# A change to a kernel

A Trainium2 kernel in raw Bass. Each change is traced through the code before it is run; then its result is given, and at the end why.

## The inputs

From the reference program:

~~~python
kernel_name = 'mk_gnn_ffn_d2_gnn_r16_6e0166'
~~~

The reference program's inputs, by name, type and shape:

~~~text
x: float32 [6250, 256]
src: int32 [100000]
dst: int32 [100000]
edge_attr_64: float32 [100000, 64]
edge_weight: float32 [100000]
L0_gnn_w_self: float32 [256, 256]
L0_gnn_w_neigh: float32 [256, 256]
L0_ffn_sW1: float32 [256, 256]
L0_ffn_sb1: float32 [256]
L0_ffn_sW2: float32 [256, 128]
L0_ffn_sb2: float32 [128]
L0_ffn_sW3: float32 [128, 256]
L0_ffn_sb3: float32 [256]
L0_ffn_eW1: float32 [4, 256, 128]
L0_ffn_eb1: float32 [4, 128]
L0_ffn_eW2: float32 [4, 128, 64]
L0_ffn_eb2: float32 [4, 64]
L0_ffn_eW3: float32 [4, 64, 256]
L0_ffn_eb3: float32 [4, 256]
L0_ffn_gW: float32 [256, 4]
L0_ffn_gb: float32 [4]
L1_gnn_u: float32 [64, 128]
L1_gnn_W1: float32 [448, 512]
L1_gnn_b1: float32 [512]
L1_gnn_W2: float32 [512, 256]
L1_gnn_b2: float32 [256]
L1_ffn_Wg: float32 [8, 256]
L1_ffn_bg: float32 [8]
L1_ffn_W1: float32 [8, 1024, 256]
L1_ffn_b1: float32 [8, 1024]
L1_ffn_W2: float32 [8, 256, 1024]
L1_ffn_b2: float32 [8, 256]
~~~

## The kernel

This version passes the check below. Parts that the changes do not touch are left out, as marked.

~~~python
import concourse.bass as bass
from concourse import mybir
from contextlib import ExitStack
import itertools
import math
P = 128
D = 256
N = 6250
NT = -(-N // P)
NP = NT * P
G = 7
NG = NT // G
E = 100000
RUN = 4
# ... lines 15 to 19 left out
SLOTS = 7
ITS = RUNS // SLOTS
assert ITS * SLOTS == RUNS
# ... lines 23 to 28 left out
assert QC * QJ == NC
# ... lines 30 to 39 left out
assert NI_A % 8 == 0 and FIRST % 8 == 0 and UNTIL % 8 == 0
assert RUNS + NT - 1 <= NI_A <= NI4
# ... lines 42 to 46 left out
assert ITS4 * STEP4 + HALF4 == NL and max(ITEMS4) <= IJ * P
assert COUNT_ITS * SLOTS + 1 == NT + 1
assert COUNT_ITS * SLOTS + NT + 1 - SLOTS <= FIRST
NRANK = RANKS * (UNTIL - FIRST) // 8
assert NRANK >= NT + 1
EA = 64
ER = EA + 2
RING = 8
assert NC + P <= 2 * 512
NX = 8
HX = 1024
# ... lines 58 to 67 stand in the diff
ARENA = 27160
LN_EPS = 1e-5
f32 = mybir.dt.float32
i32 = mybir.dt.int32
bf16 = mybir.dt.bfloat16
ALU = mybir.AluOpType
ACT = mybir.ActivationFunctionType
AX = mybir.AxisListType
ds = bass.ds
class Room:
    def __init__(self, whole, at, end):
        self.whole, self.at, self.end = whole, at, end
    def take(self, shape, dt):
        n = math.prod(shape[1:])
        assert self.at + n <= self.end, (shape, self.at, self.end)
# ... lines 83 to 90 left out
    def __init__(self, engine, sem, base=0):
        self.engine, self.sem, self.base, self.n = engine, sem, base, 0
# ... lines 93 to 101 left out
assert sum(CHAINS, ()) == tuple(range(G))
XN_PARTS = (range(0, 4), range(4, G))
assert NB % 5 == 0
# ... lines 105 to 112 left out
assert QUARTERS == 4 and QUARTERS * SC * NG == NC and 4 * SC // EACH == 28
assert NC % (2 * SC) == 0 and SC % EACH == 0 and 2 * SC % (TURNS * EACH) == 0
def build(nc, a, out):
# ... lines 116 to 120 left out
    def sem(name):
        return ctx.enter_context(nc.semaphore(name))
    def dram(name, shape, dt=f32):
        return nc.dram_tensor(name, shape, dt, kind="Internal").ap()
    with ctx:
        xn_d = dram("xn_rows", [NP, D])
        edges_d = dram("sorted_edges", [EP, ER])
        item_d = dram("item_rows", [2, NL], i32)
        xd_d = dram("dispatched", [NX * CAP + SPARE * P, ED])
        degrees_d = dram("degrees_moved", [NB, P])
        hx_d = dram("hidden_parts", [NG * P, 4 * G * P])
        psum = ctx.enter_context(nc.psum_tensor("psum", [P, 8, 512], f32))
        ident = sb("ident", [P, P])
# ... lines 134 to 145 left out
        pos_i = sb("pos_i", [P, NC], i32, early)
        front = sb("front", [P, 5 * NC], f32, early)
        stage = front[:, 0:2 * SC * ER].rearrange("p (h c f) -> p h c f", h=2, c=SC)
        assert 2 * SC * ER <= 5 * NC
        s_att = [sem(f"attributes_loaded{h}") for h in range(2)]
        s_sca = [sem(f"scattered{turn}") for turn in range(TURNS)]
        s_const = sem("constants")
# ... lines 153 to 175 left out
        def alone(engine):
            engine.sem_inc(s_turn, 1)
# ... lines 178 to 204 left out
        if True:
            it_src = sb("it_src", [P, NC], i32, ph)
            dst_c = sb("dst_c", [P, NC], f32, ph)
            w_c = sb("w_c", [P, NC], f32, ph)
            rows = sb("rows", [P, SLOTS * RUN, D], f32, ph)
# ... lines 210 to 212 left out
            raw_i = shared[0:QC, 3 * QJ * P:5 * QJ * P].bitcast(i32).rearrange("p (n j e) -> p n j e", n=2, j=QJ)
            idx = sb("idx", [P, SLOTS * RUN], i32, ph)
            tile_b0 = sb("tile_b0", [P, NI4 + AHEAD], f32, ph)
            row_i = sb("row_i", [1, 4, NI4 + AHEAD], i32, ph)
            row4_i = sb("row4_i", [1, 2, NL], i32, ph)
            iota_i = sb("iota_i", [P, P], i32, ph)
            dst_i = front[:, 0 * NC:1 * NC].bitcast(i32)
            src_i = front[:, 1 * NC:2 * NC].bitcast(i32)
# ... lines 221 to 226 left out
            thr_i = sb("thr_i", [P, NB + 2], i32, ph)
            item_i = sb("item_i", [P, IJ], i32, ph)
# ... lines 229 to 232 left out
            st_i = sb("st_i", [P, NB + 1], i32, ph)
            up_i = sb("up_i", [P, NB + 1], i32, ph)
            c0_i = sb("c0_i", [P, NB + 1], i32, ph)
            c1_i = sb("c1_i", [P, NB + 1], i32, ph)
# ... lines 237 to 245 left out
            sev_i = sb("sev_i", [P, IJ], i32, ph)
            sev_q = sb("sev_q", [P, IJ], i32, ph)
            base = sb("base", [P, len(SEGMENTS), NRANK], f32, ph)
            bnum = sb("bnum", [P, NRANK], f32, ph)
            bnum_i = sb("bnum_i", [P, NRANK], i32, ph)
# ... lines 251 to 253 left out
            zero = sb("zero", [P, ED], f32, ph)
# ... lines 255 to 271 left out
            with nc.Block() as block:
# ... lines 273 to 295 left out
                def _(pool):
# ... lines 297 to 321 left out
                    def gathers(it, first):
                        for u in range(SLOTS):
# ... lines 324 to 330 left out
                            for c in range(u * RUN, (u + 1) * RUN):
                                pool.indirect_dma_start(
                                    out=rows[:, c, :], out_offset=None, in_=xn_d,
                                    in_offset=bass.IndirectOffsetOnAxis(ap=idx[:, c:c + 1], axis=0)).then_inc(s_gat[u], 16)
# ... lines 335 to 340 left out
                    for c in range(BEGUN):
# ... lines 342 to 344 left out
                        pool.indirect_dma_start(
                            out=edges_d, out_offset=bass.IndirectOffsetOnAxis(ap=pos_i[:, c:c + 1], axis=0),
                            in_=stage[:, 0, c, :], in_offset=None).then_inc(s_sca[batch % TURNS], 16)
                @block.scalar
                def _(act):
                    act.wait_ge(s_own, 2)
                    act.wait_ge(s_const, 7)
                    act.dma_start(xd_d[NX * CAP:NX * CAP + SPARE * P, :].rearrange("(r p) d -> p r d", p=P),
                                  zero[:, :].unsqueeze(1).to_broadcast([P, SPARE, ED])).then_inc(s_xdz, 16)
                    act.dma_start(out["y"][NP:NP + P, :], zero[:, 0:D]).then_inc(s_xdz, 16)
                    def deviation(g):
                        act.wait_ge(s_var, g + 1)
                        nc.scalar.activation(sd[:, :], mv[:, :, 1], ACT.Sqrt, bias=eps[:, :]).then_inc(s_sd, 1)
                    def normalised(g):
# ... lines 359 to 361 left out
                        for k in XN_PARTS[0]:
                            t = g * G + k
                            nc.scalar.activation(xn_st[:, k, :], xr[:, t, :], ACT.Identity,
                                                 bias=nmr[:, t:t + 1], scale=rstd[:, t:t + 1]).then_inc(s_xn[0], 1)
# ... lines 366 to 371 left out
                    def indices(part, first):
                        c0, c1 = IDX_PARTS[part] * RUN, IDX_PARTS[part + 1] * RUN
                        nc.scalar.activation(idx[:, c0:c1], it_src[:, ds(first + c0, c1 - c0)], ACT.Copy).then_inc(s_idx, 1)
# ... lines 375 to 381 left out
                    def source_count(b):
                        act.wait_ge(s_const, 1)
# ... lines 384 to 391 left out
                    def weigh(it, u):
                        act.wait_ge(s_const, 1)
# ... lines 394 to 413 left out
                def _(dve):
# ... lines 415 to 418 left out
                    dve.wait_ge(s_const, 11)
# ... lines 420 to 435 left out
                    def columns(n, to):
                        for h, (j0, j1) in enumerate(COL_PARTS):
                            dve.wait_ge(s_et, 2 * n + h + 1)
                            here = psum[:, 2 * n + h, 0:(j1 - j0) * QC]
                            if n == 0:
                                last = nc.vector.tensor_scalar(to[:, j0 * QC:j1 * QC], here, float(NP - 1), None, ALU.min)
                            else:
                                last = nc.vector.tensor_copy(to[:, j0 * QC:j1 * QC], here)
                            last.then_inc(s_ec, 1)
# ... lines 445 to 594 left out
                    with dve.Fori(FIRST // RING, UNTIL // RING) as it:
                        def ranks(r):
# ... lines 597 to 606 left out
                            nc.vector.copy_predicated(pos[:, :], mask.bitcast(i32), rank[:, :]).then_inc(s_rank, 1)
# ... lines 608 to 619 left out
                def _(pe):
                    pe.sem_inc(s_mm, RING)
                    pe.wait_ge(s_const, 11)
                    def columns(n):
                        for h, (j0, j1) in enumerate(COL_PARTS):
                            for j in range(j0, j1):
                                last = nc.tensor.transpose(psum[:, 2 * n + h, (j - j0) * QC:(j - j0 + 1) * QC], raw_f[:, n, j, :], ident[0:QC, 0:QC])
                            last.then_inc(s_et, 1)
# ... lines 628 to 686 left out
        flat = acc[:, :, :].rearrange("p b d -> p (b d)")
# ... lines 688 to 690 left out
        if True:
# ... lines 692 to 727 left out
            def columns(c):
                return slice(CHAINS[c][0] * P, (CHAINS[c][-1] + 1) * P)
# ... lines 730 to 744 left out
            fw2 = sb("fw2", [P, NX, HX // P, D], f32, weights)
            fb1 = sb("fb1", [P, NX, HX // P], f32, weights)
# ... lines 747 to 820 left out
            with nc.Block() as block:
# ... lines 822 to 872 left out
                def _(pool):
# ... lines 874 to 884 left out
                    for c in range(BEGUN, NC):
# ... lines 886 to 892 left out
                        pool.indirect_dma_start(
                            out=edges_d, out_offset=bass.IndirectOffsetOnAxis(ap=pos_i[:, c:c + 1], axis=0),
                            in_=stage[:, q % 2, c % SC, :], in_offset=None).then_inc(s_sca[turn], 16)
# ... lines 896 to 904 left out
                def _(act):
                    act.wait_ge(s_w3, 16 * 18)
                    act.wait_ge(s_c3, 7)
                    def xn_rows(c, g):
# ... lines 909 to 911 left out
                        for k in CHAINS[c]:
                            t = g * G + k
                            nc.scalar.activation(xs[:, k, :], xr[:, t, :], ACT.Identity,
                                                 bias=nmr[:, t:t + 1], scale=rstd[:, t:t + 1]).then_inc(s_xs, 1)
# ... lines 916 to 923 left out
                    def deviation3(c, g):
                        act.wait_ge(s_v3, nth(c, g) + 1)
                        nc.scalar.activation(ln["sd"][:, span(c)], ln["mv"][:, span(c), 1], ACT.Sqrt, bias=eps[:, :]).then_inc(s_sd3, 1)
                    def ffn_rows(c, g):
# ... lines 928 to 930 left out
                        for k in CHAINS[c]:
                            last = nc.scalar.activation(yr[:, k, :], xr[:, g * G + k, :], ACT.Identity,
                                                        bias=ln["nmr"][:, k:k + 1], scale=ln["rstd"][:, k:k + 1])
                        last.then_inc(s_y, 1)
                    def ffn(c, g):
# ... lines 936 to 940 left out
                        for m in range(6):
# ... lines 942 to 945 left out
                            nc.scalar.activation(h1[:, m, columns(c)], psum[:, 4 * c + m % 3, 0:w], ACT.Relu, bias=b1[:, m:m + 1]).then_inc(s_h1c, 1)
                        for m in range(3):
                            act.wait_ge(s_h2, nth(c, g) * 3 + m + 1)
                            nc.scalar.activation(h2[:, m, columns(c)], psum[:, 4 * c + m, 0:w], ACT.Relu, bias=b2[:, m:m + 1]).then_inc(s_h2c, 1)
                    def deviation4(c, g):
                        act.wait_ge(s_v6, nth(c, g) + 1)
                        nc.scalar.activation(ln["sd"][:, span(c)], ln["mv"][:, span(c), 1], ACT.Sqrt, bias=eps[:, :]).then_inc(s_sd6, 1)
                    def first_rows(c, g):
                        act.wait_ge(s_ln6, nth(c, g) + 1)
                        act.wait_ge(s_t2, 2 * nth(c, g) + 2)
                        for k in CHAINS[c]:
                            last = nc.scalar.activation(yr[:, k, :], xr[:, g * G + k, :], ACT.Identity,
                                                        bias=ln["nmr"][:, k:k + 1], scale=ln["rstd"][:, k:k + 1])
                        last.then_inc(s_a5, 1)
                    def part_out(c, g):
                        w = len(CHAINS[c]) * P
                        for m in range(4):
                            act.wait_ge(s_h5, nth(c, g) * 4 + m + 1)
                            nc.scalar.activation(h1[:, m, columns(c)], psum[:, 4 * c + m % 2, 0:w], ACT.Copy).then_inc(s_hc5, 1)
                        act.wait_ge(s_hc5, nth(c, g) * 4 + 4)
                        act.dma_start(hx_d[g * P:(g + 1) * P, :].rearrange("p (m n) -> p m n", m=4)[:, :, columns(c)],
                                      h1[:, 0:4, columns(c)]).then_inc(s_hxo[c], 16)
# ... lines 968 to 1000 left out
                    act.dma_start(tile_bi[:, :], item_d[0:1, :].partition_broadcast(P).squeeze(1)).then_inc(s_rst, 16)
# ... lines 1002 to 1025 left out
                def _(pe):
                    pe.wait_ge(s_w3, 16 * 18)
                    pe.wait_ge(s_c3, 7)
                    def gnn(c, g):
                        n = len(CHAINS[c])
                        def transposes(i):
# ... lines 1032 to 1035 left out
                            for j in range(4):
                                rows = xs[:, k, j * P:(j + 1) * P] if j < 2 else acc[:, g * G + k, (j - 2) * P:(j - 1) * P]
# ... lines 1038 to 1060 left out
                    def ffn(c, g):
# ... lines 1062 to 1095 left out
                        for q in range(2):
                            pe.wait_ge(s_h2c, nth(c, g) * 3 + q + 1)
                            nc.tensor.matmul(psum[:, b + q, 0:w], pair[:, q, :], cfT[0:4, columns(c)], start=True, stop=True).then_inc(s_gbr, 1)
# ... lines 1099 to 1106 left out
                    def part(c, g):
                        w, b = len(CHAINS[c]) * P, 4 * c
                        pe.wait_ge(s_a5, nth(c, g) + 1)
                        turn(c, 0, s_t5)
                        pe.wait_ge(s_tc5, 2 * nth(c, g) + 2)
                        for m in range(4):
                            if m >= 2:
                                pe.wait_ge(s_hc5, nth(c, g) * 4 + m - 1)
                            for j in range(2):
                                last = nc.tensor.matmul(psum[:, b + m % 2, 0:w], gw1[:, j, m, :], yT[:, j, columns(c)], start=j == 0, stop=j == 1)
                            last.then_inc(s_h5, 1)
                    for g in range(NG + 1):
# ... lines 1119 to 1126 left out
                        if g:
                            part(1, g - 1)
# ... lines 1129 to 1137 left out
                    with pe.Fori(0, ITS4) as it:
# ... lines 1139 to 1143 left out
                    nc.tensor.transpose(psum[:, HALF4, 0:NB], degrees[:, :], ident[0:NB, 0:NB]).then_inc(s_deg, 1)
                @block.vector
                def _(dve):
# ... lines 1147 to 1197 left out
                    def gates(c, g):
# ... lines 1199 to 1216 left out
                        nc.vector.tensor_copy(cfT[:, columns(c)], psum[0:5, 4 * c + 3, 0:w]).then_inc(s_cTc, 1)
                        for q in range(2):
                            dve.wait_ge(s_gbr, nth(c, g) * 2 + q + 1)
                            dve.wait_ge(s_h2c, nth(c, g) * 3 + q + 2)
                            here = h2[:, 1 + q, columns(c)]
# ... lines 1222 to 1276 left out
                    def onehots(it, u):
                        dve.wait_ge(s_row4[u], it * 16 + 16)
                        dve.wait_ge(s_prd, STEP4 - RING + it * STEP4 + u + 1)
                        nc.vector.scalar_tensor_tensor(
                            hot4[:, u % RING, :, :], iota4.unsqueeze(1).to_broadcast([P, RUN, P]), tile_b[:, ds(it * STEP4 + u, 1)],
                            rows4[:, u, :, EA + 1:EA + 2].bitcast(i32).to_broadcast([P, RUN, P]), ALU.add, ALU.is_equal).then_inc(s_one, 1)
                    for u in range(HALF4):
                        onehots(0, u)
                    def add(it, u, tile):
                        dve.wait_ge(s_prd, STEP4 + it * STEP4 + u + 1)
                        dve.wait_ge(s_add, RING + it * STEP4 + u)
                        there = aggT[:, ds(tile, 1), :].squeeze(1)
                        nc.vector.tensor_tensor(there, there, psum[0:EA + 1, bank4(u), 0:P], ALU.add).then_inc(s_add, 1)
                    def tiles_of(first):
                        return nc.values_load_multi_w_load_instructions(
                            items4[0:1, ds(first, HALF4)], [mybir.EngineType.DVE], min_val=0, max_val=NB - 1,
                            skip_runtime_bounds_check_because="a tile's number is a count of at most NB - 1 buckets")[1]
                    with dve.Fori(0, ITS4) as it:
# ... lines 1295 to 1318 left out
        if True:
            def part(whole, first, *shape):
                n = math.prod(shape)
                names = "abc"[:len(shape)]
                return whole[:, first:first + n].rearrange(f"p ({' '.join(names)}) -> p {' '.join(names)}",
                                                           **dict(zip(names[1:], shape[1:])))
            flat = sums[:, :, :].rearrange("p b n -> p (b n)")
            fb2 = part(flat, 0, NX, D)
            zero8 = flat[:, NX * D:NX * D + ED]
            ge8 = part(flat[0:1, :], NX * D + ED, NTAB, NX)
            after = itertools.accumulate([NX * D + ED + NTAB * NX, NTAB, NTAB, NTAB, NTAB] + [NX] * 6 + [2 * (NX + 1), NX + 1, NX, 2 * NX]
                                         + [2 * (NX + 1)] * 2 + [4 * (NX + 1)])
            off_f, row_b = part(flat[0:1, :], next(after), NTAB), part(flat[0:1, :], next(after), NTAB)
            etab, rtab = part(flat[0:1, :], next(after), NTAB).bitcast(i32), part(flat[0:1, :], next(after), NTAB).bitcast(i32)
            part_f, pad_f, nb_f = part(flat, next(after), NX), part(flat, next(after), NX), part(flat, next(after), NX)
            pad_i, nb_i, nb_s = (part(flat, first, NX).bitcast(i32) for first in itertools.islice(after, 3))
            end8, used8 = part(flat, next(after), 2, NX + 1), part(flat, next(after), NX + 1)
            more8, jump8 = part(flat, next(after), NX), part(flat, next(after), 2, NX)
            early, meta = part(flat, next(after), 2, 1 + NX), part(flat, next(after), 2, 1 + NX)
# ... lines 1338 to 1346 stand in the diff
            wide_xT = xr[:, 0:2, :]
            wide_hT = xr[:, 2:2 + HX // P, :]
            wide_w = xr[:, 6 + HX // P:6 + HX // P + 4 * HX // D, :].rearrange("p (u c m) d -> p u c (m d)", u=2, c=2)
            wide_y = xr[:, 2 + HX // P:6 + HX // P, :].rearrange("p (u h) d -> p u h d", u=2)
            s_in = [sem(f"block_loaded{u}") for u in range(2)]
            s_wn = [sem(f"block_weights_loaded{u}") for u in range(2)]
# ... lines 1353 to 1361 stand in the diff
            s_yb = sem("block_rows")
            s_meta = sem("block_tokens_copied")
            s_yw = sem("block_rows_weighted")
            s_yo = sem("block_summed")
            M = HX // P
            TURNED = NWIDE + 1
            LOADED = (NWIDE + 2) // 2 * 32
            HALF_M = M // 2 * NWIDE
            ADDED = 2 * NWIDE
            NARROW = NWIDE + 2
            LAST = NX * CAP + (SPARE - 1) * P
# ... lines 1373 to 1384 left out
            with nc.Block() as block:
                @block.sync
                def _(sp):
                    def second_weights(e):
                        sp.dma_start(fw2[:, e, :, :], a["f_W2"][e].rearrange("(m p) n -> p m n", p=P)).then_inc(s_w7, 16)
# ... lines 1390 to 1397 left out
                    with nc.allow_non_contiguous_dma(reason="the experts' biases by hidden unit"):
                        sp.dma_start(fb1[:, :, :], a["f_b1"].rearrange("e (m p) -> p e m", p=P)).then_inc(s_w7, 16)
# ... lines 1400 to 1402 left out
                    sp.dma_start(fb2, a["f_b2"].partition_broadcast(P)).then_inc(s_w7, 16)
# ... lines 1404 to 1406 left out
                    def expert(j):
                        return sp.value_load(etab[0:1, ds(j, 1)], min_val=0, max_val=NX - 1)
                    def weights_of(e, u, signal):
                        sp.dma_start(wide_w[:, u, :, :], a["f_W1"][ds(e, 1), :, :].squeeze(0).rearrange("(c p) n -> p c n", p=P)).then_inc(signal, 16)
                    def load_wide(j, u):
                        first = sp.value_load(rtab[0:1, ds(j, 1)], min_val=0, max_val=LAST - P)
                        sp.dma_start(wide_x[:, u, :, :], xd_d[ds(first, W), :].rearrange("(p h) d -> p h d", h=2)).then_inc(s_in[u], 16)
                    for u in range(2):
                        weights_of(expert(u), u, s_in[u])
# ... lines 1416 to 1418 left out
                    with sp.Fori(0, NWIDE // 2 - 1) as it:
                        for u in range(2):
                            j = it * 2 + u + 2
                            e = expert(j)
                            sp.wait_ge(s_xc, j)
                            load_wide(j, u)
                            weights_of(e, u, s_in[u])
                    sp.wait_ge(s_pad, 16 * NX)
                    def load_narrow(j, u):
                        first = sp.value_load(rtab[0:1, ds(j + NARROW, 1)], min_val=0, max_val=LAST)
                        sp.dma_start(xb[:, u, :], xd_d[ds(first, P), :]).then_inc(s_in[u], 16)
                    for u in range(2):
                        sp.wait_ge(s_in[u], 16 * NWIDE)
                        sp.sem_inc(s_in[u], 32)
                        load_narrow(u, u)
# ... lines 1434 to 1451 stand in the diff
                    pool.iota(run_i[:, :], pattern=[[CAP, NX]], base=-1, channel_multiplier=0).then_inc(s_c5, 1)
                    pool.iota(token[:, :], pattern=[[P, NT]], base=0, channel_multiplier=1).then_inc(s_c5, 1)
                    pool.iota(off_i[:, 0:NWIDE + 2], pattern=[[W, NWIDE + 2]], base=0, channel_multiplier=0).then_inc(s_c5, 1)
                    pool.iota(off_i[:, NWIDE + 2:NTAB], pattern=[[P, NBLK + 2]], base=0, channel_multiplier=0).then_inc(s_c5, 1)
                    pool.iota(part_i[:, :], pattern=[[0, NX]], base=0, channel_multiplier=1).then_inc(s_c5, 1)
                    def dispatch(g):
                        pool.wait_ge(s_pl7, g + 1)
                        for k in range(G):
                            for n in range(2):
                                pool.indirect_dma_start(
                                    out=xd_d, out_offset=bass.IndirectOffsetOnAxis(ap=id6[:, g % 3, n, k:k + 1], axis=0),
                                    in_=xs6[:, g % 3, k, :], in_offset=None).then_inc(s_dp[k], 16)
# ... lines 1464 to 1472 left out
                    pool.iota(zero8[:, D:D + 1].bitcast(i32), pattern=[[0, 1]], base=NP, channel_multiplier=1).then_inc(s_c5, 1)
# ... lines 1474 to 1476 left out
                    for e in range(NX):
                        pool.indirect_dma_start(out=xd_d, out_offset=bass.IndirectOffsetOnAxis(ap=pad_i[:, e:e + 1], axis=0),
                                                in_=zero8, in_offset=None).then_inc(s_pad, 16)
# ... lines 1480 to 1483 left out
                    def wide_tokens(j, u):
                        pool.wait_ge(s_xc, j + 1)
                        alone(pool)
                        pool.tensor_copy(wide_meta[:, u, :, :], wide_early[:, u, :, :]).then_inc(s_meta, 1)
                    wide_tokens(0, 0)
                    with pool.Fori(0, NWIDE // 2) as it:
                        for u in range(2):
                            j = it * 2 + u
                            wide_tokens(j + 1, 1 - u)
                            for h in range(2):
                                pool.wait_ge(s_yw, j * 2 + h + 1)
                                alone(pool)
                                pool.indirect_dma_start(
                                    out=out["y"], out_offset=bass.IndirectOffsetOnAxis(ap=wide_meta[:, u, h, 0:1].bitcast(i32), axis=0),
                                    in_=wide_y[:, u, h, :], in_offset=None, compute_op=ALU.add).then_inc(s_yo, 16)
                            pool.wait_ge(s_yo, (j + 1) * 32)
                    def tokens(j, u):
# ... lines 1501 to 1518 stand in the diff
                    def deviation(ln, g, s_v, s_sd):
                        act.wait_ge(s_v, PHASES + g + 1)
                        nc.scalar.activation(ln["sd"][:, :], ln["mv"][:, :, 1], ACT.Sqrt, bias=eps[:, :]).then_inc(s_sd, 1)
                    def node_rows(g):
                        for k in range(G):
                            t = g * G + k
                            last = nc.scalar.activation(spread[:, k, :], ident[:, :], ACT.Copy, scale=rcount[:, ds(t, 1)])
                        last.then_inc(s_a5, 1)
                    def hidden(g):
                        for q in range(8):
                            m, (c0, c1) = q % 4, HALVES[q // 4]
                            act.wait_ge(s_hadd, g * 8 + q + 1)
                            nc.scalar.activation(h5[:, m, c0:c1], h5[:, m, c0:c1], ACT.Relu,
                                                 bias=hbias[:, m:m + 1]).then_inc(s_hc5, 1)
                    def gate_rows(g):
# ... lines 1534 to 1536 left out
                        for k in range(G):
                            nc.scalar.activation(xs6[:, g % 3, k, 0:D], xr[:, ds(g * G + k, 1), :].squeeze(1), ACT.Identity,
                                                 bias=ln6["nmr"][:, k:k + 1], scale=ln6["rstd"][:, k:k + 1]).then_inc(s_y6, 1)
# ... lines 1540 to 1542 left out
                    def gate_columns(g):
                        for k in range(G):
                            act.wait_ge(s_t6, g * G + k + 1)
                            nc.scalar.activation(yT5[:, k % 2, :, :],
                                                 psum[:, k % 2, 0:2 * P].rearrange("p (c n) -> p c n", c=2), ACT.Copy).then_inc(s_tc6, 1)
# ... lines 1548 to 1550 left out
                    hidden(0)
                    act.wait_ge(s_t5, PHASES * 2 + 4)
                    node_rows(2)
                    for g in range(1, NG):
                        deviation(ln6, g - 1, s_v6, s_sd6)
                        gate_rows(g - 1)
                        hidden(g)
# ... lines 1558 to 1571 left out
                    act.sem_inc(s_yb, 1)
                    with act.Fori(0, NWIDE // 2) as it:
                        for u in range(2):
                            j = it * 2 + u
                            e = act.value_load(etab[0:1, ds(j, 1)], min_val=0, max_val=NX - 1)
                            for m in (0, 4):
                                act.wait_ge(s_const, 1)
                                act.wait_ge(s_m1, j * M + m + 2)
                                for i in range(2):
                                    nc.scalar.activation(wide_hT[:, m + i, :], psum[:, 1 + m // 2, i * W:(i + 1) * W], ACT.Relu,
                                                         bias=fb1[:, ds(e, 1), m + i]).then_inc(s_hta, 1)
                            act.wait_ge(s_meta, j + 1)
                            for h in range(2):
                                act.wait_ge(s_const, 1)
# ... lines 1586 to 1611 stand in the diff
                    for m in range(4):
                        last = nc.tensor.matmul(psum[:, 0, m:m + 1], gw1u[:, m, :], u0[:, :], start=True, stop=True)
                    last.then_inc(s_u5, 1)
                    def reciprocals(g):
                        pe.wait_ge(s_a5, PHASES + g + 1)
                        for n, (c0, c1) in enumerate(HALVES):
                            nc.tensor.matmul(psum[0:EA, n, 0:c1 - c0], ones[:, 0:EA], spread[:, c0 // P:c1 // P, :].rearrange("p k n -> p (k n)"),
                                             start=True, stop=True).then_inc(s_t5, 1)
                    def hidden(g):
                        pe.wait_ge(s_tc5, PHASES * 2 + g * 2 + 2)
                        pe.wait_ge(s_x3, g * G)
                        for q in range(8):
                            m, (c0, c1) = q % 4, HALVES[q // 4]
                            if q >= 4:
                                pe.wait_ge(s_hadd, g * 8 + q - 3)
                            mean = aggT[0:EA, ds(g * G + c0 // P, (c1 - c0) // P), :].rearrange("p k n -> p (k n)")
                            nc.tensor.matmul(psum[:, 4 + q % 4, 0:c1 - c0], gw1e[:, m, :], mean, start=True, stop=True).then_inc(s_h5, 1)
# ... lines 1629 to 1642 left out
                    def turn(g, k):
# ... lines 1644 to 1646 left out
                        for c in range(2):
                            last = nc.tensor.transpose(psum[:, k % 2, c * P:(c + 1) * P], xs6[:, g % 3, k, c * P:(c + 1) * P], ident[:, :])
# ... lines 1649 to 1660 left out
                    hidden(0)
# ... lines 1662 to 1664 left out
                    for g in range(1, NG):
                        hidden(g)
# ... lines 1667 to 1688 left out
                    def expert(j):
                        return pe.value_load(etab[0:1, ds(j, 1)], min_val=0, max_val=NX - 1)
                    def wide_transpose(j, u, n):
                        pe.wait_ge(s_in[u], n)
                        if not isinstance(j, int):
                            pe.wait_ge(s_xc, j)
                        for c in range(2):
                            for h in range(2):
                                last = nc.tensor.transpose(psum[:, 0, c * W + h * P:c * W + (h + 1) * P],
                                                           wide_x[:, u, h, c * P:(c + 1) * P], ident[:, :])
# ... lines 1699 to 1701 left out
                    with pe.Fori(0, NWIDE // 2) as it:
                        for u in range(2):
                            j = it * 2 + u
                            e = expert(j)
                            pe.wait_ge(s_xc, j + 1)
                            for m in range(M):
                                for c in range(2):
                                    last = nc.tensor.matmul(psum[:, 1 + m // 2, m % 2 * W:(m % 2 + 1) * W],
                                                            wide_w[:, u, c, m * P:(m + 1) * P], wide_xT[:, c, :],
                                                            start=c == 0, stop=c == 1)
                                last.then_inc(s_m1, 1)
                            wide_transpose(j + 1, 1 - u, it * 32 + 32 + u * 32)
                            for h in range(2):
                                for m in range(M):
                                    if h == 0 and m % 2 == 0:
                                        pe.wait_ge((s_hta, s_htd)[m // 2 % 2], j * (M // 2) + m // 4 * 2 + 2)
                                    if h == 0 and m == 0:
                                        pe.wait_ge(s_yb, j * 2 + 1)
                                    last = nc.tensor.matmul(psum[:, 5 + h, 0:D], wide_hT[:, m, h * P:(h + 1) * P],
                                                            fw2[:, ds(e, 1), m, :].squeeze(1), start=m == 0, stop=m == M - 1)
                                last.then_inc(s_m2, 1)
                    def transpose_x(j, u, n):
                        pe.wait_ge(s_in[u], n + LOADED)
                        pe.wait_ge(s_xc, j + TURNED)
                        for c in range(2):
                            last = nc.tensor.transpose(psum[:, 0, c * P:(c + 1) * P], xb[:, u, c * P:(c + 1) * P], ident[:, :])
                        last.then_inc(s_xt, 1)
# ... lines 1729 to 1760 stand in the diff
                    dve.wait_ge(s_c5, NG + 6)
                    own.add(nc.vector.tensor_copy(rev5[:, :], rev5_i[:, :]))
                    own.add(nc.vector.tensor_copy(run0[:, :], run_i[:, :]))
                    own.add(nc.vector.tensor_copy(run6[:, :], run_i[:, :]))
                    dve.wait_ge(s_u5, 1)
                    nc.vector.tensor_tensor(hbias[:, :], psum[:, 0, 0:4], gb1[:, :], ALU.add).then_inc(s_gl6, 1)
                    def node_columns(g):
                        for n, (c0, c1) in enumerate(HALVES):
                            dve.wait_ge(s_t5, PHASES * 2 + g * 2 + n + 1)
                            mean = aggT[0:EA, ds(g * G + c0 // P, (c1 - c0) // P), :]
# ... lines 1771 to 1777 left out
                    def statistics(g, k):
                        dve.wait_ge(s_x3, g * G + k + 1)
                        last = nc.vector.bn_stats(ln6["stats"][:, k, :], xr[:, ds(g * G + k, 1), :].squeeze(1))
                        if k == G - 1:
                            own.add(last)
                    def node_sums(g, ks):
                        for k in ks:
                            dve.wait_ge(s_o5, g * G + k + 1)
                            x = xr[:, ds(g * G + k, 1), :].squeeze(1)
# ... lines 1787 to 1801 left out
                    def gates(g):
# ... lines 1803 to 1810 left out
                        own.add(nc.vector.tensor_copy(xs6[:, g % 3, :, D].bitcast(i32), token[:, ds(g * G, G)]))
# ... lines 1812 to 1816 left out
                        own.add(nc.vector.tensor_tensor(xs6[:, g % 3, :, D + 1:ED], gt5["sc"][:, :, :], gt5["sc2"][:, :, :], ALU.add))
# ... lines 1818 to 1856 left out
                    nc.vector.memset(zero8[:, D + 1:ED], 0.0).then_inc(s_n7, 1)
# ... lines 1858 to 1873 left out
                    own.add(nc.vector.tensor_scalar(end8[:, 0, 1:NX + 1], jump8[:, 0, :], float(NWIDE), float(W), ALU.min, ALU.mult))
# ... lines 1875 to 1890 left out
                    def kinds():
                        return ((0, 0, NWIDE + 2), (1, NWIDE + 2, NTAB))
# ... lines 1893 to 1898 left out
                    own.add(nc.vector.tensor_copy(etab[:, :], row_b[:, :]))
# ... lines 1900 to 1904 left out
                    own.add(nc.vector.tensor_scalar(off_f[:, NWIDE + 2:NTAB], off_f[:, NWIDE + 2:NTAB], used8[0:1, 0:1], None, ALU.add))
# ... lines 1906 to 1913 left out
                    def wide_columns(j, u):
                        dve.wait_ge(s_xt, j + 1)
                        if not isinstance(j, int):
                            dve.wait_ge(s_meta, j)
                        nc.vector.tensor_copy(wide_early[:, u, :, :], wide_x[:, u, :, D:ED])
                        nc.vector.tensor_copy(wide_xT[:, :, :].rearrange("p c n -> p (c n)"), psum[:, 0, :]).then_inc(s_xc, 1)
                    wide_columns(0, 0)
                    with dve.Fori(0, NWIDE // 2) as it:
                        for u in range(2):
                            j = it * 2 + u
                            e = dve.value_load(etab[0:1, ds(j, 1)], min_val=0, max_val=NX - 1)
                            for m in (2, 6):
                                dve.wait_ge(s_m1, j * M + m + 2)
                                for i in range(2):
                                    nc.vector.tensor_scalar(wide_hT[:, m + i, :], psum[:, 1 + m // 2, i * W:(i + 1) * W], fb1[:, ds(e, 1), m + i],
                                                            0.0, ALU.add, ALU.max).then_inc(s_htd, 1)
                            wide_columns(j + 1, 1 - u)
                            dve.wait_ge(s_meta, j + 1)
                            for h in range(2):
                                dve.wait_ge(s_m2, j * 2 + h + 1)
                                nc.vector.tensor_tensor(wide_y[:, u, h, :], psum[:, 5 + h, 0:D], fb2[:, ds(e, 1), :].squeeze(1),
                                                        ALU.add).then_inc(s_yb, 1)
                    def columns(j, u):
                        dve.wait_ge(s_xt, j + 1 + TURNED)
                        if not isinstance(j, int):
# ... lines 1939 to 1964 stand in the diff
    from concourse import mybir as _mybir
    from concourse.bass_utils import run_bass_kernel_spmd as _run
    given = {name: _np.asarray(v) for name, v in inputs.items()}
    arrays = {
        "x": _np.pad(given["x"], ((0, NP - N), (0, 0))),
        "src": _np.pad(given["src"], (0, EP - E), constant_values=PAD_KEY),
        "dst": _np.pad(given["dst"], (0, EP - E), constant_values=PAD_KEY),
        "w": _np.pad(given["edge_weight"], (0, EP - E)),
        "attr": _np.concatenate([_np.pad(given["edge_attr_64"], ((0, EP - E), (0, 0))), _np.ones((EP, 1), _np.float32),
                                 _np.pad(given["src"], (0, EP - E), constant_values=PAD_KEY).astype(_np.int32).view(_np.float32)[:, None]], axis=1),
# ... lines 1975 to 1996 left out
~~~

## The check

Each version is built for the chip and then run in the instruction-level simulator with its race detector on. The run must end, and the outputs must be finite and agree with the reference within bounds. A version can fail by a data race, a semaphore race, a deadlock, NaN or inf, wrong values, a read of memory that it has not written, or a refusal by the build. The simulator fills memory that was never written with NaN and refuses most reads of bytes that still belong to an earlier tile. The race detector takes semaphore waits and drains, with what follows from them, as order. Queue order serves between TensorE's matmuls and transposes, except in the row-tile case below; on another engine it does not order a compute instruction's write after an earlier compute instruction's read, whatever the distance. It also counts as data races, when nothing orders them, two engines on one PSUM bank and 32-partition quadrant, reads included; two matmuls from different row tiles of one tiling mode into one bank and quadrant; and two Pool instructions in which different Q7 cores both read or both write the same 16 partitions, the cores being counted from each operand's start partition. A wait on an engine's compute instruction covers its earlier compute instructions. Most reads of SBUF or PSUM bytes last written under another tensor's name are refused, padding included.

## Change 1, to the kernel above

~~~diff
--- before.py
+++ after.py
@@ -58,10 +58,9 @@
 W = 2 * P
 NWIDE = -(-(2 * NP - NX * (W - 1)) // W)
 NBLK = (2 * NP - NWIDE * W + NX * (P - 1)) // P
-NBLK += NBLK % 2
 NTAB = NWIDE + 2 + NBLK + 2
 SPARE = NBLK + 2 - (2 * NP - NWIDE * W) // P
-assert NWIDE % 2 == 0 and SPARE * P >= 2 * W and W == D
+assert NWIDE % 2 == 0 and NBLK % 2 == 1 and SPARE * P >= 2 * W and W == D
 CAP = NP + P
 ED = D + 1 + NX
 assert NG % 2 == 1
@@ -1338,9 +1337,8 @@
             wide_early, wide_meta = part(flat, next(after), 2, 2, 1 + NX), part(flat, next(after), 2, 2, 1 + NX)
             flat = hx5[:, :, :].rearrange("p m n -> p (m n)")
             xb = part(flat, 0, 2, ED)
-            hs = flat[:, 2 * ED:2 * ED + HX]
-            hT = part(flat, 2 * ED + HX, HX // P, P)
-            yb = part(flat, 2 * ED + 2 * HX, 2, D)
+            hT = part(flat, 2 * ED, HX // P, P)
+            yb = part(flat, 2 * ED + HX, 2, D)
             flat = h5[:, :, :].rearrange("p m n -> p (m n)")
             xbT = part(flat, 0, 2, 2, P)
             wide_x = part(flat, 4 * P, 2, 2, ED)
@@ -1353,9 +1351,6 @@
             s_xt = sem("block_transposed")
             s_xc = sem("block_columns")
             s_m1 = sem("block_hidden_products")
-            s_hsa = sem("block_hidden_half_a")
-            s_hsd = sem("block_hidden_half_d")
-            s_ht = sem("block_hidden_transposed")
             s_hta = sem("block_relu_a")
             s_htd = sem("block_relu_d")
             s_m2 = sem("block_products")
@@ -1434,18 +1429,17 @@
                         e = expert(NARROW + u)
                         sp.wait_ge(s_xc, NWIDE + u)
                         weights_of(e, u, s_wn[u])
-                    with sp.Fori(0, NBLK // 2) as it:
+                    def next_narrow(j, u):
+                        e = expert(j + 2 + NARROW)
+                        sp.wait_ge(s_xc, j + 1 + TURNED)
+                        load_narrow(j + 2, u)
+                        sp.wait_ge(s_m1, (j + 1) * M + M * NWIDE)
+                        weights_of(e, u, s_wn[u])
+                    with sp.Fori(0, NBLK // 2 - 1) as it:
                         for u in range(2):
-                            j = it * 2 + u
-                            e = expert(j + 2 + NARROW)
-                            sp.wait_ge(s_xc, j + 1 + TURNED)
-                            load_narrow(j + 2, u)
-                            sp.wait_ge(s_m1, j * 2 + 2 + M * NWIDE)
-                            weights_of(e, u, s_wn[u])
+                            next_narrow(it * 2 + u, u)
+                    next_narrow(NBLK - 3, 0)
                     sp.wait_ge(s_yo, 16 * (ADDED + NBLK))
-                    for u in range(2):
-                        sp.wait_ge(s_in[u], LOADED + 16 * (NBLK // 2 + 1))
-                        sp.wait_ge(s_wn[u], 16 * (NBLK // 2 + 1))
                 @block.gpsimd
                 def _(pool):
                     pool.iota(rev5_i[:, :], pattern=[[-1, NX]], base=NX, channel_multiplier=0).then_inc(s_c5, 1)
@@ -1501,18 +1495,19 @@
                         pool.wait_ge(s_xc, j + 1 + TURNED)
                         alone(pool)
                         pool.tensor_copy(meta[:, u, :], early[:, u, :]).then_inc(s_meta, 1)
-                    for u in range(2):
-                        tokens(u, u)
+                    tokens(0, 0)
+                    def narrow_sums(j, u, landed):
+                        pool.wait_ge(s_yw, j + 1 + ADDED)
+                        alone(pool)
+                        pool.indirect_dma_start(
+                            out=out["y"], out_offset=bass.IndirectOffsetOnAxis(ap=meta[:, u, 0:1].bitcast(i32), axis=0),
+                            in_=yb[:, u, :], in_offset=None, compute_op=ALU.add).then_inc(s_yo, 16)
+                        pool.wait_ge(s_yo, landed + 16 * ADDED)
                     with pool.Fori(0, NBLK // 2) as it:
                         for u in range(2):
-                            j = it * 2 + u
-                            pool.wait_ge(s_yw, j + 1 + ADDED)
-                            alone(pool)
-                            pool.indirect_dma_start(
-                                out=out["y"], out_offset=bass.IndirectOffsetOnAxis(ap=meta[:, u, 0:1].bitcast(i32), axis=0),
-                                in_=yb[:, u, :], in_offset=None, compute_op=ALU.add).then_inc(s_yo, 16)
-                            pool.wait_ge(s_yo, it * 32 + u * 16 + 16 + 16 * ADDED)
-                            tokens(j + 2, u)
+                            tokens(it * 2 + u + 1, 1 - u)
+                            narrow_sums(it * 2 + u, u, it * 32 + u * 16 + 16)
+                    narrow_sums(NBLK - 1, 0, NBLK * 16)
                 @block.scalar
                 def _(act):
                     act.wait_ge(s_w3, 16 * (18 + 8))
@@ -1586,26 +1581,22 @@
                                 act.wait_ge(s_yb, j * 2 + h + 2)
                                 nc.scalar.activation(wide_y[:, u, h, :], wide_y[:, u, h, :], ACT.Copy,
                                                      scale=wide_meta[:, u, h, ds(e + 1, 1)]).then_inc(s_yw, 1)
-                    def copy_hidden(j):
-                        act.wait_ge(s_m1, 2 * j + 1 + M * NWIDE)
-                        nc.scalar.activation(hs[:, 0:512], psum[:, 1, :], ACT.Copy).then_inc(s_hsa, 1)
-                    copy_hidden(0)
+                    def narrow(j, u):
+                        e = act.value_load(etab[0:1, ds(j + NARROW, 1)], min_val=0, max_val=NX - 1)
+                        for m in (0, 4):
+                            act.wait_ge(s_const, 1)
+                            act.wait_ge(s_m1, j * M + m + 2 + M * NWIDE)
+                            for i in range(2):
+                                nc.scalar.activation(hT[:, m + i, :], psum[:, 1 + m // 2, i * P:(i + 1) * P], ACT.Relu,
+                                                     bias=fb1[:, ds(e, 1), m + i]).then_inc(s_hta, 1)
+                        act.wait_ge(s_yb, j + 2 + ADDED)
+                        act.wait_ge(s_const, 1)
+                        act.wait_ge(s_meta, j + 1 + TURNED)
+                        nc.scalar.activation(yb[:, u, :], yb[:, u, :], ACT.Copy, scale=meta[:, u, ds(e + 1, 1)]).then_inc(s_yw, 1)
                     with act.Fori(0, NBLK // 2) as it:
                         for u in range(2):
-                            j = it * 2 + u
-                            e = act.value_load(etab[0:1, ds(j + NARROW, 1)], min_val=0, max_val=NX - 1)
-                            act.wait_ge(s_ht, 2 * j + 1)
-                            act.wait_ge(s_const, 1)
-                            act.wait_ge(s_m2, j + ADDED)
-                            for m in range(4):
-                                nc.scalar.activation(hT[:, m, :], psum[:, 3, m * P:(m + 1) * P], ACT.Relu,
-                                                     bias=fb1[:, ds(e, 1), m]).then_inc(s_hta, 1)
-                            act.wait_ge(s_ht, 2 * j + 2)
-                            copy_hidden(j + 1)
-                            act.wait_ge(s_yb, j + 2 + ADDED)
-                            act.wait_ge(s_const, 1)
-                            act.wait_ge(s_meta, j + 1 + TURNED)
-                            nc.scalar.activation(yb[:, u, :], yb[:, u, :], ACT.Copy, scale=meta[:, u, ds(e + 1, 1)]).then_inc(s_yw, 1)
+                            narrow(it * 2 + u, u)
+                    narrow(NBLK - 1, 0)
                 @block.tensor
                 def _(pe):
                     pe.wait_ge(s_w3, 16 * (18 + 8))
@@ -1729,32 +1720,30 @@
                     def hidden(j, u, n):
                         pe.wait_ge(s_xc, j + 1 + TURNED)
                         pe.wait_ge(s_wn[u], n)
-                        for half in range(2):
+                        for m in range(M):
                             for c in range(2):
-                                last = nc.tensor.matmul(psum[:, 1 + half, :], xbT[:, u, c, :],
-                                                        wide_w[:, u, c, half * 512:(half + 1) * 512], start=c == 0, stop=c == 1)
+                                last = nc.tensor.matmul(psum[:, 1 + m // 2, m % 2 * P:(m % 2 + 1) * P],
+                                                        wide_w[:, u, c, m * P:(m + 1) * P], xbT[:, u, c, :], start=c == 0, stop=c == 1)
                             last.then_inc(s_m1, 1)
+                    def rows(j, u, e):
+                        for m in range(M):
+                            if m % 2 == 0:
+                                pe.wait_ge((s_hta, s_htd)[m // 2 % 2], j * (M // 2) + m // 4 * 2 + 2 + HALF_M)
+                            if m == 0:
+                                pe.wait_ge(s_yb, j + ADDED)
+                            last = nc.tensor.matmul(psum[:, 5 + u, 0:D], hT[:, m, :], fw2[:, ds(e, 1), m, :].squeeze(1), start=m == 0, stop=m == M - 1)
+                        last.then_inc(s_m2, 1)
                     transpose_x(0, 0, 16)
-                    transpose_x(1, 1, 16)
-                    hidden(0, 0, 16)
                     with pe.Fori(0, NBLK // 2) as it:
                         for u in range(2):
                             j = it * 2 + u
-                            pe.wait_ge(s_hsa, j + 1)
-                            pe.wait_ge(s_hsd, j + 1)
-                            for m in range(M):
-                                last = nc.tensor.transpose(psum[:, 3 + m // 4, m % 4 * P:(m % 4 + 1) * P], hs[:, m * P:(m + 1) * P], ident[:, :])
-                                if m % 4 == 3:
-                                    last.then_inc(s_ht, 1)
-                            transpose_x(j + 2, u, it * 16 + 32)
-                            hidden(j + 1, 1 - u, it * 16 + 16 + u * 16)
                             now = expert(j + NARROW)
-                            pe.wait_ge(s_hta, j * 4 + 4 + HALF_M)
-                            pe.wait_ge(s_htd, j * 4 + 4 + HALF_M)
-                            pe.wait_ge(s_yb, j + 1 + ADDED)
-                            for m in range(M):
-                                last = nc.tensor.matmul(psum[:, 5, 0:D], hT[:, m, :], fw2[:, ds(now, 1), m, :].squeeze(1), start=m == 0, stop=m == M - 1)
-                            last.then_inc(s_m2, 1)
+                            hidden(j, u, it * 16 + 16)
+                            transpose_x(j + 1, 1 - u, it * 16 + 16 + u * 16)
+                            rows(j, u, now)
+                    now = expert(NBLK - 1 + NARROW)
+                    hidden(NBLK - 1, 0, NBLK // 2 * 16 + 16)
+                    rows(NBLK - 1, 0, now)
                 @block.vector
                 def _(dve):
                     own = Chain(dve, s_own5)
@@ -1939,26 +1928,23 @@
                             dve.wait_ge(s_meta, j - 1 + TURNED)
                         nc.vector.tensor_copy(early[:, u, :], xb[:, u, D:ED])
                         nc.vector.tensor_copy(xbT[:, u, :, :].rearrange("p c n -> p (c n)"), psum[:, 0, 0:2 * P]).then_inc(s_xc, 1)
-                    def copy_hidden(j):
-                        dve.wait_ge(s_m1, 2 * j + 2 + M * NWIDE)
-                        nc.vector.tensor_copy(hs[:, 512:1024], psum[:, 2, :]).then_inc(s_hsd, 1)
                     columns(0, 0)
-                    columns(1, 1)
-                    copy_hidden(0)
+                    def narrow(j, u, more=True):
+                        e = dve.value_load(etab[0:1, ds(j + NARROW, 1)], min_val=0, max_val=NX - 1)
+                        for m in (2, 6):
+                            dve.wait_ge(s_m1, j * M + m + 2 + M * NWIDE)
+                            for i in range(2):
+                                nc.vector.tensor_scalar(hT[:, m + i, :], psum[:, 1 + m // 2, i * P:(i + 1) * P],
+                                                        fb1[:, ds(e, 1), m + i], 0.0, ALU.add, ALU.max).then_inc(s_htd, 1)
+                        if more:
+                            columns(j + 1, 1 - u)
+                        dve.wait_ge(s_meta, j + 1 + TURNED)
+                        dve.wait_ge(s_m2, j + 1 + ADDED)
+                        nc.vector.tensor_tensor(yb[:, u, :], psum[:, 5 + u, 0:D], fb2[:, ds(e, 1), :].squeeze(1), ALU.add).then_inc(s_yb, 1)
                     with dve.Fori(0, NBLK // 2) as it:
                         for u in range(2):
-                            j = it * 2 + u
-                            e = dve.value_load(etab[0:1, ds(j + NARROW, 1)], min_val=0, max_val=NX - 1)
-                            dve.wait_ge(s_ht, 2 * j + 2)
-                            dve.wait_ge(s_m2, j + ADDED)
-                            for m in range(4, M):
-                                nc.vector.tensor_scalar(hT[:, m, :], psum[:, 4, (m - 4) * P:(m - 3) * P], fb1[:, ds(e, 1), m], 0.0,
-                                                        ALU.add, ALU.max).then_inc(s_htd, 1)
-                            columns(j + 2, u)
-                            copy_hidden(j + 1)
-                            dve.wait_ge(s_m2, j + 1 + ADDED)
-                            dve.wait_ge(s_meta, j + 1 + TURNED)
-                            nc.vector.tensor_tensor(yb[:, u, :], psum[:, 5, 0:D], fb2[:, ds(e, 1), :].squeeze(1), ALU.add).then_inc(s_yb, 1)
+                            narrow(it * 2 + u, u)
+                    narrow(NBLK - 1, 0, False)
 def kernel(**inputs):
     import numpy as _np
     import concourse.bacc as _bacc
~~~

### Trace

1. Hunks in order.
 - Constants: NBLK is no longer rounded up to even; the assert now demands an odd NBLK. NTAB and SPARE follow it.
 - hx5 carve-up: hs is removed; hT moves to 2*ED and yb to 2*ED+HX.
 - Semaphores s_hsa, s_hsd and s_ht are removed.
 - SP: next_narrow, a loop of NBLK//2-1 trips plus one peeled call. The final waits on s_in and s_wn go.
 - Pool: tokens runs one block ahead, then narrow_sums; the last block is peeled.
 - ACT: narrow applies Relu straight from banks 1 and 3 into hT.
 - PE: hidden makes transposed products in banks 1 to 4; rows writes bank 5+u; the transposes of hs go.
 - DVE: narrow reads banks 2 and 4 and then 5+u; columns runs one block ahead.

2. Constants. NT=49, NP=6272, 2*NP=12544. NWIDE=ceil((12544-2040)/256)=42. NBLK=(12544-10752+1016)//128=21, which is odd, so the assert holds. NTAB=44+23=67, SPARE=23-14=9, and 9*128=1152>=512. Are 21 blocks enough? After 42 full wide blocks 1792 rows remain, and the sum of ceilings over 8 experts is at most (1792+1016)/128=21.9, so 21. At least 14 are used, so at most 23-14=9 table entries idle, which equals SPARE. The narrow off_i slice has NTAB-44=23 elements and its iota pattern has NBLK+2=23. The lines deriving the table are partly left out; the printed shapes follow NTAB.

3. Derived counts: M=8, TURNED=43, LOADED=704, HALF_M=168, ADDED=84, NARROW=44. At the end of the wide loop: s_xt=s_xc=s_meta=43, s_m1=336, s_hta=s_htd=168, s_m2=84, s_yw=84, s_yb=1+84=85, s_yo=1344.

4. SP loads. Blocks 0 and 1 are loaded first. The loop runs 9 trips, j=0..17, loading 2..19; the peeled next_narrow(18,0) loads 20, with table index 64<67. Buffer 0 gets 11 loads, buffer 1 gets 10. Is xb[u] free? `sp.wait_ge(s_xc, j + 1 + TURNED)` means columns(j) finished. That engine's earlier copy of early from xb is covered, and the PE transposes were behind s_xt. Is wide_w[u] free? `s_m1, (j + 1) * M + M * NWIDE` is reached by the eighth product of block j: 344 for j=0, 488 for j=18. Closed.

5. PE load waits. transpose_x(0,0,16) needs s_in[0]>=720 (704 plus 16). Block 1 takes n=16 on buffer 1; block 2 (it=0,u=1) takes 32 on buffer 0; block 20 (it=9,u=1) takes 144+16+16=176=11*16. hidden uses s_wn[u]>=it*16+16, and block 20 uses 176: one initial load plus ten for u=0. Every load is thus awaited by PE, so dropping SP's tail waits leaves no DMA outstanding. The final wait is 16*(84+21), and the adds deliver exactly that.

6. hidden's operands. Stationary wide_w[:,u,c,m*P..] is [128,128] and moving xbT[:,u,c,:] is [128,128]; the output is 128 columns at bank 1+m//2, half m%2. Two groups share one bank and use start: does the second clear the first? The first group is complete before the second starts, and the Trainium skill's PSUM page says such a start clears bits, not data. The first half survives.

7. Banks 1 to 4 against readers. ACT waits s_m1 at j*8+m+2+336 for m=0,4: both halves of bank 1 or 3 are written. DVE does the same for m=2,6 with banks 2 and 4. No two readers share a bank. hidden(j+1) overwrites after rows(j), whose waits are hta>=168+4j+2, htd>=168+4j+2, hta>=168+4j+4 and htd>=168+4j+4. ACT and DVE each give four increments a block, so all eight reads are behind these. For block 0 the wide loop's h==0 waits give the same for j=41.

8. hT reuse. ACT and DVE no longer wait on s_m2 before writing hT. Can block j overwrite hT while rows(j-1) reads it? The write waits for a product of hidden(j), issued after rows(j-1) on PE. The TensorE page says matmuls start and complete in program order, so the write is ordered.

9. Bank 0 and xbT. transpose_x(j) waits s_xc>=j+43, so columns(j-1) has read bank 0. columns(j) writes xbT[u] after transposes that follow hidden(j-1), hence after hidden(j-2), the last reader of that half.

10. Banks 5 and 6. rows waits s_yb>=j+84, one lower than before. Is that too low? j=0 needs 84: initial 1 plus wide blocks 0..40 (82) plus the h=0 add of block 41, the last reader of bank 5. j=1 needs 85, the h=1 add on bank 6. j=2 needs 86, block 0's add on bank 5. For j=20, 104 is block 18's add. The lower count fits the two banks.

11. Pool metadata. The order is tokens(0), then tokens(j+1), narrow_sums(j). tokens(j+1) rewrites the meta half of block j-1 after narrow_sums(j-1) waited for s_yw (ACT's scale read finished) and for its scatter to land. Landed counts: j=0 gives 16; it=4,u=1 gives 160; it=9,u=1 gives 320; the peeled block gives 336, each plus 1344. columns(j) writes early[u] after s_meta>=j-1+43, which is tokens(j-2) done. Block 0 has no such wait but is the first user of its half.

12. yb reuse. DVE writes yb[u] for block j after `s_meta, j + 1 + TURNED`, that is tokens(j). In the new Pool order this follows narrow_sums(j-2), whose landing wait frees yb[u]. ACT then waits s_yb>=j+86, exactly block j's add, and s_meta for tokens(j) before scaling.

13. Cycles. At block j, DVE finishes its Relu half, then columns(j+1), which needs PE's transposes after hidden(j); none of this needs rows(j). tokens(j) needs narrow_sums(j-2), dependent only on ACT's block j-2. PE's rows(j) needs both Relu halves, already issued without waiting on rows(j). SP runs ahead behind s_xc and s_m1 of older blocks. The last DVE block skips columns, and PE makes no transposes for block 21, so no wait is left unmet.

14. hx5: 2*265+1024+512=2066 elements, below the former 3090. hT and yb sit on bytes once used by the hidden sums; hT's first write follows s_m1 past the whole wide phase and yb's follows s_m2. All eight hT parts and each yb half are written before being read. ACT and DVE may read PSUM and write SBUF; fb1 slices are [P,1], of the wide loop's form.

15. Weighing. The riskiest access is PE's write of bank 5+u under the lowered s_yb count, closed by step 10; next is hT without s_m2, closed by PE completion order. No fault emerged in the printed lines; the unprinted table lines are the remaining uncertainty. The forecast is a pass.

Verdict before the run: it passes the check (chance of passing: 88 in 100).

### Result

The version passed the check. It also gave the right result on a Trainium2 chip.

## Why change 1 passed

A near version failed with a data race:

~~~text
PsumBankConflict: PSUM bank conflict (core 0): Activation READ(psum) and the earlier PE WRITE(psum) both use PSUM bank 1, partitions 0-31, and nothing orders them: the earlier instruction is PE instruction #5781 and engine Activation is only synchronized with PE instructions through #5777.
Prior Instruction I-15016 :  PE Matmult out=[dt.float32@psum_set+896:[[4096, 128], [1, 128]]] in=[dt.float32@arena_set+22170:[[27160, 128], [1, 128]], dt.float32@xr_set+4992:[[12544, 128], [1, 128]]] start_tensor_calc=False stop_tensor_calc=True tile_size=(128, 128) tile_position=(0, 0)  update:S[block_hidden_products]++1
[cut]
~~~

From that version to this one:

~~~diff
--- before.py
+++ after.py
@@ -1588,5 +1588,5 @@
                             act.wait_ge(s_m1, j * M + m + 2 + M * NWIDE)
                             for i in range(2):
-                                nc.scalar.activation(hT[:, m + i, :], psum[:, 1 + 2 * u + m // 4, (m % 4 + i) * P:(m % 4 + i + 1) * P], ACT.Relu,
+                                nc.scalar.activation(hT[:, m + i, :], psum[:, 1 + m // 2, i * P:(i + 1) * P], ACT.Relu,
                                                      bias=fb1[:, ds(e, 1), m + i]).then_inc(s_hta, 1)
                         act.wait_ge(s_yb, j + 2 + ADDED)
@@ -1723,5 +1723,5 @@
                         for m in range(M):
                             for c in range(2):
-                                last = nc.tensor.matmul(psum[:, 1 + 2 * u + m // 4, m % 4 * P:(m % 4 + 1) * P],
+                                last = nc.tensor.matmul(psum[:, 1 + m // 2, m % 2 * P:(m % 2 + 1) * P],
                                                         wide_w[:, u, c, m * P:(m + 1) * P], xbT[:, u, c, :], start=c == 0, stop=c == 1)
                             last.then_inc(s_m1, 1)
@@ -1935,5 +1935,5 @@
                             dve.wait_ge(s_m1, j * M + m + 2 + M * NWIDE)
                             for i in range(2):
-                                nc.vector.tensor_scalar(hT[:, m + i, :], psum[:, 1 + 2 * u + m // 4, (m % 4 + i) * P:(m % 4 + i + 1) * P],
+                                nc.vector.tensor_scalar(hT[:, m + i, :], psum[:, 1 + m // 2, i * P:(i + 1) * P],
                                                         fb1[:, ds(e, 1), m + i], 0.0, ALU.add, ALU.max).then_inc(s_htd, 1)
                         if more:
~~~

The place most easily broken is the split of the eight hidden products over PSUM banks. ACT waits `act.wait_ge(s_m1, j * M + m + 2 + M * NWIDE)`, so at m=0 only products 0 and 1 are known to be complete. `psum[:, 1 + m // 2, ...]` makes those two products the whole use of bank 1 by this block. Products 2 to 7 go to banks 2, 3 and 4, with ACT reading 1 and 3 and DVE reading 2 and 4. Before `hidden` of the next block refills them, `rows` has waited for both Relu semaphores.

The near version used `1 + 2 * u + m // 4`: four products per bank under the same two-product waits. Its message names a PE write at psum+896, which is 512+384: bank 1, product m=3, u=0. ACT was synchronized only through #5777. With #5781 the second matmul of product 3 and two matmuls per product, #5777 ends product 1, exactly what the m=0 wait gives.

The deciding rule is in the check and in the Trainium skill's PSUM page: two engines may not use one bank and quadrant at once, even at different columns. In that layout DVE's m=2 read shared ACT's bank as well; the message does not name that pair, so a second conflict is likely.

The trace in hindsight. The forecast was right. Step 7 decided it: ACT's and DVE's waits cover both halves of each bank, and no two readers share one. Its count of four increments per engine and block holds. Step 15 ranked the lowered `s_yb` count as the riskiest access; the near run failed in bank 1 instead. The pass settles the doubts over `s_yb` and hT on the schedules run. Step 2 rested on left-out table lines and step 14 on left-out uses of hx5; the run supports both, and the chip's right result agrees.

To carry over. When a matmul loop is re-split over PSUM banks with early partial reads, check that each reader's semaphore count covers every product still to be written to its bank and quadrant, unless the writer waits for that read before it writes there, and that no other engine reads that bank and quadrant meanwhile.
